# A change to a kernel

A Trainium2 kernel in raw Bass. Each change is traced through the code before it is run; then its result is given, and at the end why.

## The inputs

From the reference program:

~~~python
kernel_name = 'mk_vit_tower_d2_tok_img1024_r4_3e6fa6'
~~~

The reference program's inputs, by name, type and shape:

~~~text
x: float32 [16, 3, 112, 112]
L0_tok_W: float32 [256, 768]
L0_attn_Wq: float32 [256, 256]
L0_attn_Wk: float32 [256, 256]
L0_attn_Wv: float32 [256, 256]
L0_attn_Wb: float32 [256, 4]
L0_attn_conv_q: float32 [4, 256]
L0_attn_conv_k: float32 [4, 256]
L0_attn_conv_v: float32 [4, 256]
L0_attn_g_rms: float32 [64]
L0_attn_Wo: float32 [256, 256]
L0_attn_ln_g: float32 [256]
L0_attn_ln_b: float32 [256]
L0_ffn_wr: float32 [256, 8]
L0_ffn_br: float32 [8]
L0_ffn_w1: float32 [8, 256, 1024]
L0_ffn_b1: float32 [8, 1024]
L0_ffn_w2: float32 [8, 1024, 256]
L0_ffn_b2: float32 [8, 256]
L1_attn_norm_in_w: float32 [256]
L1_attn_conv_w: float32 [256, 1, 4]
L1_attn_conv_b: float32 [256]
L1_attn_q_w: float32 [256, 1024]
L1_attn_k_w: float32 [256, 1024]
L1_attn_v_w: float32 [256, 1024]
L1_attn_out_w: float32 [1024, 256]
L1_attn_alpha_w: float32 [256, 1024]
L1_attn_alpha_b: float32 [1024]
L1_attn_beta_w: float32 [256, 16]
L1_attn_beta_b: float32 [16]
L1_attn_head_norm_w: float32 [16, 64]
L1_attn_u1_w: float32 [256, 64]
L1_attn_u1_b: float32 [64]
L1_attn_u2_w: float32 [64, 256]
L1_attn_u2_b: float32 [256]
L1_attn_ff_norm_w: float32 [256]
L1_attn_ff_w1: float32 [256, 1024]
L1_attn_ff_w3: float32 [256, 1024]
L1_attn_ff_w2: float32 [1024, 256]
L1_ffn_w1: float32 [1024, 256]
L1_ffn_b1: float32 [1024]
L1_ffn_w2: float32 [256, 1024]
L1_ffn_b2: float32 [256]
~~~

## The kernel

This version passes the check below. Parts that the changes do not touch are left out, as marked.

~~~python
import concourse.bass as bass
from concourse import mybir
from contextlib import ExitStack
F32 = mybir.dt.float32
BF16 = mybir.dt.bfloat16
I32 = mybir.dt.int32
ALU = mybir.AluOpType
ACT = mybir.ActivationFunctionType
AX = mybir.AxisListType
P = 128
B, T, TP = 16, 49, 64
D, KT = 256, 2
BP, HB = B // 2, B // 2
HN = HB * T
PATCH, PK = 768, 6
E, FF, FT = 8, 1024, 8
# ... lines 17 to 33 stand in the diff
MASK, _at = {}, 0
for _name, _n in [("strict", T), ("upto", T), ("diag", T)] + [(f"level{h}", NSLOT) for h in LEVELS]:
# ... lines 36 to 42 stand in the diff
        def sb(name, cols, dt=F32):
            return ctx.enter_context(nc.sbuf_tensor(name, [P, cols], dt))
        def sem(name):
            return ctx.enter_context(nc.semaphore(name))
        par = sb("par", NPAR)
        con = sb("con", NCON)
# ... lines 49 to 55 stand in the diff
        work = sb("work", 4 * B * TP)
        WK = work[:, :].rearrange("p (s b t) -> p s b t", s=4, b=B)
        XC, SQ = WK[:, 0:2], WK[:, 2:4]
# ... lines 59 to 66 stand in the diff
            assert off + n <= AR, (off, n)
            return arena[:, off:off + n]
        PS = ctx.enter_context(nc.psum_tensor("PS", [P, 8, 512], F32))
        def bank(i, p=slice(0, P)):
            return PS[p, i, 0:HN].rearrange("p (b t) -> p b t", b=HB)
        def c(name):
            return con[:, CON[name][0]:CON[name][0] + CON[name][1]]
        def mask(name):
            return msk[:, MASK[name][0]:MASK[name][0] + MASK[name][1]]
        def pcol(name, j=0, p=slice(0, P)):
            return par[p, PAR[name][0] + j:PAR[name][0] + j + 1]
        def half(x, n, t0=0):
            if len(x.shape) == 3:
                return x[:, HB * n:HB * n + HB, t0:t0 + T]
            return x[:, :, HB * n:HB * n + HB, t0:t0 + T]
        def over(x, k):
            return x.unsqueeze(1).broadcast_to([x.shape[0], k] + list(x.shape[1:]))
        wb0 = small[:, 0:8].rearrange("p (k n) -> p k n", k=2)
# ... lines 85 to 91 stand in the diff
        TS0 = at(0, T * 2 * TP)
        WO0 = at(7776, KT * D).rearrange("p (k n) -> p k n", k=KT)
        CV = at(8288, 6 * B * 52).rearrange("p (j b t) -> p j b t", j=6, b=B)
        D0 = at(8288, H0 * BP * DH).rearrange("p (h b v) -> p h b v", h=H0, b=BP)
        OT0 = at(8288 + 2048, KT * B * T).rearrange("p (k b t) -> p k b t", k=KT, b=B)
        KQ = at(13280, 4 * B * TP).rearrange("p (g c b t) -> p g c b t", g=2, c=2, b=B)
        VF = at(17376, 2 * B * TP).rearrange("p (g b t) -> p g b t", g=2, b=B)
        NS0 = at(13280, T * 2 * T)
# ... lines 100 to 111 stand in the diff
        OT1 = at(12544, FT * B * T).rearrange("p (k b t) -> p k b t", k=FT, b=B)
        S0 = 12544 + 8192
        NS1 = at(S0, T * 2 * T)
        TS1 = at(S0 + T * 2 * T, T * 2 * TP)
# ... lines 116 to 118 left out
        QB = [at(S0 + i * big, big).rearrange("p (b t) -> p b t", b=B) for i in range(2)]
        KB = [at(S0 + (2 + i) * big, big).rearrange("p (b t) -> p b t", b=B) for i in range(2)]
        PB = [at(S0 + (4 + i) * big, big).rearrange("p (b t) -> p b t", b=B) for i in range(2)]
# ... lines 122 to 135 left out
        loads = {n: sem("loaded_" + n) for n in (
            "patches", "tok_w", "consts", "qkv0", "wo0", "v1", "out_w", "ff13", "ff2", "ffn1", "ffn2")}
        w_loaded = [sem(f"expert_loaded{i}") for i in range(2)]
        g_loaded = [sem(f"heads_loaded{i}") for i in range(2)]
        out_stored = sem("out_stored")
        zeroed = sem("zeroed")
        class Norm:
            s = {n: sem("norm_" + n) for n in
# ... lines 144 to 150 left out
            def pe(self, pe, wait):
                wait(pe)
                if self.center:
                    for n in range(2):
                        for k in range(KT):
                            m = nc.tensor.matmul(bank(n), c("mean"), half(self.src[:, k], n),
                                                 start=(k == 0), stop=(k == KT - 1))
                        m.then_inc(self.s["mean_summed"], 1)
                for n in range(2):
                    pe.wait_ge(self.s["squared"], self.v + n + 1)
                    for k in range(KT):
                        m = nc.tensor.matmul(bank(2 + n), c("mean"), half(SQ[:, k], n),
                                             start=(k == 0), stop=(k == KT - 1))
                    m.then_inc(self.s["var_summed"], 1)
            def act(self, act, wait=None):
# ... lines 166 to 172 left out
                for n in range(2):
                    act.wait_ge(self.s["var_summed"], self.v + n + 1)
                    nc.scalar.activation(sd[:, n], bank(2 + n), ACT.Sqrt,
                                         bias=c(self.eps)).then_inc(self.s["rooted"], 1)
# ... lines 177 to 199 left out
        def quantize(dve, x, tmp, man, emin, largest, s, base, dst, signed, final=None):
# ... lines 201 to 276 left out
                    nc.vector.tensor_tensor(rows_, rows_, tmp, ALU.subtract).then_inc(self.s["step"], 1)
# ... lines 278 to 339 left out
        class HeadNorm:
# ... lines 341 to 348 left out
            def act(self, act):
                self.wait(act)
                for j0 in range(0, self.n, self.grp):
# ... lines 352 to 357 left out
                    for j in js:
                        for n in range(2):
                            act.wait_ge(self.s["summed"], 2 * self.v + 2 * j + n + 1)
                            nc.scalar.activation(self.slot(j)[:, n * HN:(n + 1) * HN],
                                                 PS[:, 4 + (2 * j + n) % 4, 0:HN], ACT.Sqrt,
                                                 bias=c(self.eps), scale=1.0 / DH).then_inc(self.s["rooted"], 1)
            def pe(self, pe):
                for j in range(self.n):
                    pe.wait_ge(self.s["squared"], self.v + j + 1)
                    for n in range(2):
                        u = 2 * j + n
                        if u >= 4:
                            pe.wait_ge(self.s["rooted"], 2 * self.v + u - 3)
                        nc.tensor.matmul(PS[:, 4 + u % 4, 0:HN], c("heads"), self.slot(j)[:, n * HN:(n + 1) * HN],
                                         start=True, stop=True).then_inc(self.s["summed"], 1)
# ... lines 373 to 380 left out
        tok_mm, tok_kept = sem("tok_mm"), sem("tok_kept")
        ln_a = Norm(H, X, "eps5")
        proj0, proj0_kept = sem("proj0"), sem("proj0_kept")
        beta0_mm, beta0_kept = sem("beta0_mm"), sem("beta0_kept")
        conv0, silu0 = sem("conv0"), sem("silu0")
        qk_sq, qk_sum, qk_root, qk_inv, qk_done = [sem("qk0_" + x) for x in ("sq", "sum", "root", "inv", "done")]
        v0_turned, v0_kept = sem("v0_turned"), sem("v0_kept")
        pairs0_mm, pairs0_kept = sem("pairs0_mm"), sem("pairs0_kept")
        delta0 = Delta("d0", H0, A0, PT0, W0, A0, D0, OT0, NS0, TS0)
        hn0 = HeadNorm(OT0, 2, lambda j: pcol("g_rms"), "eps5",
                       lambda a: a.wait_ge(delta0.s["out_kept"], 4))
        wo_mm, wo_kept = sem("wo_mm"), sem("wo_kept")
# ... lines 393 to 401 stand in the diff
        b1_mm, b1_kept, v1_mm, v1_kept = sem("beta1_mm"), sem("beta1_kept"), sem("v1_mm"), sem("v1_kept")
        g_mm, g_kept, g_sq, g_sum, g_root, g_inv, g_norm = [
            sem("g_" + x) for x in ("mm", "kept", "squared", "summed", "rooted", "inverted", "normed")]
        lv_mm, lv_kept, lv_dec, lv_kd, lv_qd = [sem("level_" + x) for x in ("mm", "kept", "decays", "k", "q")]
        dg_mm = sem("diagonal_mm")
        delta1 = Delta("d1", H1, A1, PT1, W1, A1, D1, OT1, NS1, TS1)
        gate_mm, gate_act = sem("gate_mm"), sem("gate_act")
        hn1 = HeadNorm(OT1, FT, lambda j: pcol("head_norm", j), "eps6",
                       lambda a: a.wait_ge(delta1.s["out_kept"], 16))
        ow_mm, ow_kept = sem("ow_mm"), sem("ow_kept")
        rms_ff = Norm(X, None, "eps6", center=False)
        rff = sem("rms_ff_out")
        ff_mm, ff_silu, ff_g, ff_down, ff_res = [sem("ff_" + x) for x in ("mm", "silu", "gated", "down", "res")]
        ln_e = Norm(H, X, "eps5")
        wq_step, l_mm, l_relu, l_q, l_quant, l_down, fin = [
            sem("ffn_" + x) for x in ("wq", "mm", "relu", "step", "quantized", "down", "fin")]
        def wait_on(s, v):
            return lambda eng: eng.wait_ge(s, v)
# ... lines 420 to 428 left out
        def first_halves(h, tensors):
            if h <= 8:
                return [[x[:, :, 0:48].rearrange("p b (n c i) -> p b n c i", c=2, i=h)[:, :, :, 0] for x in tensors]]
            if h == 16:
                return [[x[:, :, 0:16] for x in tensors], [x[:, :, 32:48] for x in tensors]]
# ... lines 434 to 457 stand in the diff
                sp.dma_start(GW[g % 2], qka_w[g]).then_inc(g_loaded[g % 2], 16)
            sp.dma_start(OW, out_w).then_inc(loads["out_w"], 16)
            sp.wait_ge(delta1.s["delta_mm"], 2 * H1)
            sp.dma_start(FW13, ff_w13).then_inc(loads["ff13"], 16)
            sp.dma_start(FW2, ff_w2).then_inc(loads["ff2"], 16)
            sp.wait_ge(delta1.s["out_mm"], H1)
            sp.dma_start(LW1, ffn_w1).then_inc(loads["ffn1"], 16)
            sp.dma_start(LW2, ffn_w2).then_inc(loads["ffn2"], 16)
            for n in range(2):
                sp.wait_ge(fin, n + 1)
                for k in range(KT):
                    sp.dma_start(out[k * P:(k + 1) * P, HB * n:HB * n + HB, :], half(H[:, k], n)).then_inc(out_stored, 16)
# ... lines 470 to 482 stand in the diff
            for g in range(FT):
                PBg = PB[g % 2]
# ... lines 485 to 489 left out
                for l, h in enumerate(LEVELS):
                    if l:
# ... lines 492 to 501 left out
                        else:
                            nc.gpsimd.tensor_tensor(sv[:, :, :, 0], sv[:, :, :, 0],
                                                    pv[:, :, :, 1, q - 1:q].broadcast_to([P, B, n, q]),
                                                    ALU.mult).then_inc(lv_dec, 1)
# ... lines 506 to 528 left out
        def _(act):
            act.wait_ge(loads["consts"], 96)
            for u in range(4):
# ... lines 532 to 538 stand in the diff
                                     ACT.Copy).then_inc(proj0_kept, 1)
            act.wait_ge(beta0_mm, 1)
            nc.scalar.activation(beta_tok[:, 0:H0 * BP].rearrange("p (h b) -> p h b", h=H0),
# ... lines 542 to 555 left out
            delta0.act_out(act)
            delta0.act_apply(act)
# ... lines 558 to 577 stand in the diff
                act.wait_ge(conv1, 4 * (k + 1))
                nc.scalar.activation(Y[:, k, :, 0:T], Y[:, k, :, 0:T], ACT.Silu).then_inc(silu1, 1)
# ... lines 580 to 583 left out
            for g in range(FT):
# ... lines 585 to 589 left out
                for u in range(6):
                    cc, n = u // 2, u % 2
                    dst = (QB, KB, PB)[cc][g % 2]
                    act.wait_ge(g_mm, 6 * g + u + 1)
                    if cc < 2:
                        nc.scalar.activation(half(dst, n), bank(u % 4), ACT.Copy).then_inc(g_kept, 1)
# ... lines 596 to 598 left out
                        nc.scalar.activation(half(WK[:, cc], n), half(dst, n), ACT.Square).then_inc(g_sq, 1)
                    else:
                        nc.scalar.activation(half(dst, n), bank(u % 4), ACT.Sigmoid,
                                             bias=pcol("alpha_b", g)).then_inc(g_kept, 1)
                for u in range(4):
                    cc, n = u // 2, u % 2
                    act.wait_ge(g_sum, 4 * g + u + 1)
                    nc.scalar.activation(half(WK[:, cc], n), bank((2 + u) % 4), ACT.Sqrt).then_inc(g_root, 1)
            for n in range(2):
                act.wait_ge(gate_mm, n + 1)
                nc.scalar.activation(sd[0:DH, n], bank(5 + n, slice(0, DH)), ACT.Silu,
                                     bias=pcol("u1_b", 0, slice(0, DH))).then_inc(gate_act, 1)
            for u in range(4):
                act.wait_ge(gate_mm, 3 + u)
                nc.scalar.activation(half(Y[:, u // 2], u % 2), bank(7), ACT.Sigmoid,
                                     bias=pcol("u2_b", u // 2)).then_inc(gate_act, 1)
# ... lines 615 to 626 left out
            for f in range(FT):
# ... lines 628 to 630 left out
                nc.scalar.activation(QT[:, f % 2].rearrange("p (n x) -> p n x", n=2),
                                     PS[:, 4 + 2 * (f % 2):6 + 2 * (f % 2), 0:HN], ACT.Relu,
                                     bias=pcol("ffn_b1", f)).then_inc(l_relu, 1)
        @block.tensor
        def _(pe):
            pe.wait_ge(loads["tok_w"], 16)
            pe.wait_ge(loads["patches"], 16)
# ... lines 638 to 643 left out
            pe.wait_ge(loads["consts"], 96)
            ln_a.pe(pe, wait_on(tok_kept, 4))
            pe.wait_ge(loads["qkv0"], 16)
            for u in range(12):
# ... lines 648 to 650 left out
                    pe.wait_ge(proj0_kept, u - 3)
                for k in range(KT):
# ... lines 653 to 659 stand in the diff
                                         X[:, k, 2 * b:2 * b + 2].rearrange("p b t -> p (b t)"), wb0[:, k],
                                         start=(k == 0), stop=(k == KT - 1))
# ... lines 662 to 699 left out
            pe.wait_ge(loads["wo0"], 16)
# ... lines 701 to 709 left out
            for b in range(BP):
                for k in range(KT):
# ... lines 712 to 759 stand in the diff
                for k in range(KT):
# ... lines 761 to 767 stand in the diff
                b, n = u // 2, u % 2
                if u >= 4:
# ... lines 770 to 775 left out
            pe.wait_ge(v1_kept, 2 * BP)
# ... lines 777 to 901 left out
                    l_dn(f - 1)
            l_dn(FT - 1)
# ... lines 904 to 910 stand in the diff
            for j in range(6):
                dve.wait_ge(proj0_kept, 2 * (j + 1))
                conv(dve, dst0[j][:, :, 0:T], CV[:, j], taps[j // 2], TAPS * (j % 2), None, conv0, 4 * j)
            for j in range(4):
# ... lines 915 to 920 left out
                nc.vector.tensor_tensor(x, x, w, ALU.mult).then_inc(qk_done, 1)
            for b in range(BP):
                dve.wait_ge(v0_turned, b + 1)
                bt = beta_tok[:, 0:H0 * BP].rearrange("p (h b) -> p h b", h=H0)[:, :, b:b + 1]
                nc.vector.tensor_tensor(W0[:, b].rearrange("p (h v) -> p h v", h=H0),
                                        PS[:, b % 4, 0:D].rearrange("p (h v) -> p h v", h=H0),
                                        bt.broadcast_to([P, H0, DH]), ALU.mult).then_inc(v0_kept, 1)
            for u in range(4):
                g, q_ = u // 2, u % 2
                dve.wait_ge(pairs0_mm, u + 1)
                src = PS[:, 2 * (u % 2):2 * (u % 2) + 2, 0:8 * T].rearrange("p h (b c t) -> p h b c t", b=4, c=2)
# ... lines 932 to 943 left out
            for n in range(2):
                for k in range(KT):
                    y = half(Y[:, k], n)
                    dve.wait_ge(Norm.s["done"], ln_b.vc + n + 1)
                    nc.vector.tensor_scalar(y, y, pcol("ln_g", k), pcol("ln_b", k), ALU.mult, ALU.add).then_inc(aff, 1)
                dve.wait_ge(aff, 2 * (n + 1))
# ... lines 950 to 978 stand in the diff
                rms_in.dve_invert(dve, n)
                for k in range(KT):
                    nc.vector.scalar_tensor_tensor(XP1[:, k, HB * n:HB * n + HB, 3:52], half(X[:, k], n),
                                                   pcol("norm_in", k), sd[:, n], ALU.mult, ALU.mult).then_inc(cvw, 1)
            dve.wait_ge(cvw, 5)
# ... lines 984 to 990 stand in the diff
                bt = beta_tok[:, :].rearrange("p (h b) -> p h b", h=H1)[:, 8 * n:8 * n + 8, b:b + 1]
                nc.vector.tensor_tensor(W1[:, b, n * 512:(n + 1) * 512].rearrange("p (h v) -> p h v", h=8),
                                        PS[:, 4 + u % 4, :].rearrange("p (h v) -> p h v", h=8),
                                        bt.broadcast_to([P, 8, DH]), ALU.mult).then_inc(v1_kept, 1)
            def normalise(g):
                for u in range(4):
# ... lines 997 to 999 left out
                    nc.vector.tensor_scalar(w, w, 1e-6, None, ALU.add).then_inc(g_inv, 1)
# ... lines 1001 to 1004 left out
                    nc.vector.tensor_tensor(x, x, w, ALU.mult).then_inc(g_norm, 1)
# ... lines 1006 to 1019 left out
            def keep_level(g, l):
# ... lines 1021 to 1026 left out
                for cc, dst in enumerate((A1, PT1)):
                    for hd in range(2):
                        src = PS[:, pb + hd, 0:8 * 2 * ns].rearrange("p (b c s) -> p b c s", b=BP, c=2)[:, :, cc]
# ... lines 1030 to 1034 left out
            def keep_diagonal(g):
# ... lines 1036 to 1039 left out
                src = PS[:, pb:pb + 2, 0:HN].rearrange("p h (b t) -> p h b t", b=BP)
# ... lines 1041 to 1067 left out
                    nc.vector.scalar_tensor_tensor(half(SQ[:, k], n), half(X[:, k], n), pcol("ff_norm", k),
                                                   sd[:, n], ALU.mult, ALU.mult).then_inc(rff, 1)
            for f in range(FT):
                for n in range(2):
                    dve.wait_ge(ff_silu, 2 * f + n + 1)
                    g_ = G1[:, f % 3, n * HN:(n + 1) * HN]
                    nc.vector.tensor_tensor(g_, g_, PS[:, 5 + 2 * n, 0:HN], ALU.mult).then_inc(ff_g, 1)
            for n in range(2):
# ... lines 1076 to 1080 left out
                nc.vector.tensor_tensor(half(H, n), half(H, n), half(X, n), ALU.add).then_inc(ff_res, 1)
# ... lines 1082 to 1096 left out
            for n in range(2):
                z = half(Y, n)
                for k in range(KT):
                    nc.vector.tensor_scalar(z[:, k], PS[:, 2 * k + n, 0:HN].rearrange("p (b t) -> p b t", b=HB),
                                            pcol("ffn_b2", k), None, ALU.add).then_inc(l_q, 1)
# ... lines 1102 to 1104 left out
                nc.vector.tensor_tensor(half(H, n), half(H, n), z, ALU.add).then_inc(fin, 1)
# ... lines 1106 to 1108 left out
def _cols(np, v):
    v = v.reshape(-1, v.shape[-1] // P, P)
    return v.transpose(2, 0, 1).reshape(P, -1)
def _constants(np):
    c = np.zeros((P, NCON), np.float32)
    def put(name, x, rows=P):
        c[:rows, CON[name][0]:CON[name][0] + CON[name][1]] = x
    r = np.arange(P)
    put("mean", 1.0 / D)
    put("heads", (r[:, None] // DH == r[None] // DH))
    put("ident", np.eye(P))
# ... lines 1120 to 1127 stand in the diff
            for s, t in enumerate(toks):
                m[i, MASK[name][0] + s] = m[TP + i, MASK[name][0] + s] = f(i, t)
    mput("strict", lambda i, t: i < t, range(T))
# ... lines 1131 to 1136 left out
def kernel(**inputs):
# ... lines 1138 to 1143 left out
    patches = a["x"].reshape(B, 3, n, g, n, g).transpose(1, 3, 5, 0, 2, 4).reshape(PATCH, B * T)
    conv = lambda w: w.T.reshape(KT, P, TAPS).transpose(1, 0, 2).reshape(P, KT * TAPS)
    params = np.concatenate([
        conv(a["L0_attn_conv_q"]), conv(a["L0_attn_conv_k"]), conv(a["L0_attn_conv_v"]),
        np.concatenate([a["L0_attn_g_rms"]] * 2)[:, None], _cols(np, a["L0_attn_ln_g"]),
        _cols(np, a["L0_attn_ln_b"]), _cols(np, a["L1_attn_norm_in_w"]),
# ... lines 1150 to 1161 stand in the diff
    qka = np.stack([per(a["L1_attn_" + k]) for k in ("q_w", "k_w", "alpha_w")], axis=3)
    arrays = {
        "patches": _tiles(np, patches, PK), "tok_w": _tiles(np, a["L0_tok_W"].T, PK),
        "qkv0_w": np.concatenate([_tiles(np, a["L0_attn_W" + k], KT) for k in "qkv"], axis=2),
# ... lines 1166 to 1172 stand in the diff
        "ff_w2": _tiles(np, a["L1_attn_ff_w2"], FT), "ffn_w1": _tiles(np, a["L1_ffn_w1"].T, KT),
        "ffn_w2": _tiles(np, a["L1_ffn_w2"].T, FT).reshape(P, -1),
    }
    nc = bacc.Bacc("TRN2", target_bir_lowering=False, num_devices=1)
    maps, args = {}, []
    for name, x in arrays.items():
        x = np.ascontiguousarray(x)
        maps["in_" + name] = x
        args.append(nc.dram_tensor("in_" + name, x.shape, mybir.dt.from_np(x.dtype), kind="ExternalInput").ap())
# ... lines 1182 to 1185 left out
~~~

## The check

Each version is built for the chip and then run in the instruction-level simulator with its race detector on. The run must end, and the outputs must be finite and agree with the reference within bounds. A version can fail by a data race, a semaphore race, a deadlock, NaN or inf, wrong values, a read of memory that it has not written, or a refusal by the build. The simulator fills memory that was never written with NaN and refuses most reads of bytes that still belong to an earlier tile.

## Change 1, to the kernel above

~~~diff
--- before.py
+++ after.py
@@ -17,17 +17,18 @@
 H0, H1, DH = 4, 16, 64
 TAPS = 4
 LEVELS = (1, 2, 4, 8, 16, 32)
+NT = 14
 NSLOT = 24
 PAR, _at = {}, 0
 for _name, _n in (("convq", 8), ("convk", 8), ("convv", 8), ("g_rms", 1), ("ln_g", 2), ("ln_b", 2),
                   ("norm_in", 2), ("conv_w", 8), ("conv_b", 2), ("alpha_b", 8), ("head_norm", 8),
-                  ("u1_b", 1), ("u2_b", 2), ("ff_norm", 2), ("moe_b1", 64), ("ffn_b1", 8), ("ffn_b2", 2)):
+                  ("u1_b", 1), ("u2_b", 2), ("ff_norm", 2), ("ffn_b1", 8), ("ffn_b2", 2)):
     PAR[_name] = (_at, _n)
     _at += _n
 NPAR = _at
 CON, _at = {}, 0
 for _name, _n in (("mean", P), ("heads", P), ("ident", P), ("tie", E), ("eps5", 1), ("eps6", 1),
-                  ("ones_row", P), ("expert_rows", E * P)):
+                  ("ones", P), ("upto_rows", P), ("valid", 1), ("pad_rows", B // 2), ("sizes", 7), ("tiles", 14)):
     CON[_name] = (_at, _n)
     _at += _n
 NCON = _at
@@ -36,7 +37,7 @@
     MASK[_name] = (_at, _n)
     _at += _n
 NMASK = _at
-def tower(nc, patches, tok_w, qkv0_w, wo0, small_w, moe_w1, moe_w2, rows, params, consts, masks,
+def tower(nc, patches, tok_w, qkv0_w, wo0, small_w, moe_w1, moe_w2, moe_b1, moe_b2, rows, params, consts, masks,
           qka_w, v_w, out_w, u2_w, ff_w13, ff_w2, ffn_w1, ffn_w2, out):
     ctx = ExitStack()
     with ctx:
@@ -49,7 +50,7 @@
         msk = sb("msk", NMASK, I32)
         small = sb("small", 2 * (4 + 8 + 16 + 64))
         u2 = sb("u2", D)
-        row = sb("row", 8 + 16 + D)
+        row = sb("row", 8 + 16)
         H = sb("H", KT * B * TP)[:, :].rearrange("p (k b t) -> p k b t", k=KT, b=B)
         X = sb("X", KT * B * TP)[:, :].rearrange("p (k b t) -> p k b t", k=KT, b=B)
         Y = sb("Y", KT * B * TP)[:, :].rearrange("p (k b t) -> p k b t", k=KT, b=B)
@@ -59,8 +60,13 @@
         sd = sb("sd", 2 * HN)[:, :].rearrange("p (n b t) -> p n b t", n=2, b=HB)
         beta_sys = sb("beta_sys", P)[:, :].rearrange("p (c t) -> p c t", c=2)
         beta_tok = sb("beta_tok", P)
-        sc = sb("sc", 4 * BP * E)[:, :].rearrange("p (s b e) -> p s b e", s=4, b=BP)
-        scm = sb("scm", 2 * BP)[:, :].rearrange("p (s b) -> p s b", s=2)
+        sc = sb("sc", 7 * BP * E)[:, :].rearrange("p (s b e) -> p s b e", s=7, b=BP)
+        scm = sb("scm", 6 * BP)[:, :].rearrange("p (s b) -> p s b", s=6)
+        cmp = sb("cmp", NT * E)
+        place = sb("place", 2 * BP + NT, I32)
+        scatter_row, gather_row, tile_expert = place[:, 0:BP], place[:, BP:2 * BP], place[:, 2 * BP:]
+        by_expert = nc.dram_tensor("by_expert", [NT * P + BP * P, D], F32, kind="Internal").ap()
+        answers = nc.dram_tensor("answers", [NT * P, D], F32, kind="Internal").ap()
         AR = 35000
         arena = sb("arena", AR)
         def at(off, n):
@@ -85,7 +91,7 @@
         wr = small[:, 8:24].rearrange("p (k n) -> p k n", k=2)
         wb1 = small[:, 24:56].rearrange("p (k n) -> p k n", k=2)
         u1 = small[:, 56:184].rearrange("p (k n) -> p k n", k=2)
-        br_row, bb_row, b2_rows = row[0:1, 0:8], row[0:1, 8:24], row[0:E, 24:24 + D]
+        br_row, bb_row = row[0:1, 0:8], row[0:1, 8:24]
         XP = at(0, PK * B * T).rearrange("p (k n) -> p k n", k=PK)
         TW = at(4704, PK * D).rearrange("p (k n) -> p k n", k=PK)
         QW = at(6240, KT * 3 * D).rearrange("p (k n) -> p k n", k=KT)
@@ -100,12 +106,18 @@
         W0 = at(19424, BP * D).rearrange("p (b n) -> p b n", b=BP)
         A0 = at(21472, H0 * BP * T).rearrange("p (h b t) -> p h b t", h=H0, b=BP)
         PT0 = at(23040, H0 * BP * T).rearrange("p (h b t) -> p h b t", h=H0, b=BP)
-        MK = at(0, E * B * T).rearrange("p (e n) -> p e n", e=E)
-        G = at(8288, 3 * B * T).rearrange("p (s n) -> p s n", s=3)
-        OHT = at(8288 + 3 * B * T, B * TP).rearrange("p (b t) -> p b t", b=B)
+        XTOK = at(0, BP * D).rearrange("p (b n) -> p b n", b=BP)
+        XS = at(4096, 3 * D).rearrange("p (s n) -> p s n", s=3)
+        XT = at(4864, 2 * KT * P).rearrange("p (s k n) -> p s k n", s=2, k=KT)
+        G = at(5376, 2 * FT * P).rearrange("p (s f n) -> p s f n", s=2, f=FT)
+        YS = at(7424, 2 * D).rearrange("p (s n) -> p s n", s=2)
+        YG = at(8288, BP * D).rearrange("p (b n) -> p b n", b=BP)
         MW = [at(24608 + 4096 * i, 4096) for i in range(2)]
         MW1 = [w[:, 0:2048].rearrange("p (k n) -> p k n", k=KT) for w in MW]
         MW2 = [w[:, 2048:4096].rearrange("p (f n) -> p f n", f=FT) for w in MW]
+        MB1 = [at(32800 + 8 * i, 8) for i in range(2)]
+        MB2 = [at(32816 + D * i, D) for i in range(2)]
+        ZR = at(24608, NT * D)
         A1 = at(0, H1 * BP * T).rearrange("p (h b t) -> p h b t", h=H1, b=BP)
         PT1 = at(6272, H1 * BP * T).rearrange("p (h b t) -> p h b t", h=H1, b=BP)
         W1 = at(12544, BP * H1 * DH).rearrange("p (b n) -> p b n", b=BP)
@@ -393,9 +405,12 @@
         ln_b = Norm(Y, Y, "eps5")
         aff, res0 = sem("ln_affine"), sem("residual0")
         ln_c = Norm(H, X, "eps5")
-        sc_mm, sc_step, oh_turned, oh_kept, mk_mm, mk_kept = [
-            sem("route_" + x) for x in ("mm", "step", "turned", "kept", "mask_mm", "mask_kept")]
-        up_mm, gelu, masked, down_mm, moe_res = [sem("moe_" + x) for x in ("up", "gelu", "masked", "down", "res")]
+        sc_mm, sc_step, ranks_mm, x_turned, x_kept, cleared, scattered = [sem("route_" + x) for x in (
+            "scores", "step", "ranks", "turned", "x_kept", "cleared", "scattered")]
+        xs_loaded = [sem(f"rows_loaded{i}") for i in range(3)]
+        xt_mm, xt_kept, up_mm, gelu, down_mm, y_kept, stored, gathered, y_turned, moe_res = [
+            sem("moe_" + x) for x in ("rows_turned", "rows_kept", "up", "gelu", "down", "kept", "stored",
+                                      "gathered", "turned", "res")]
         ln_d = Norm(H, X, "eps5")
         rms_in = Norm(X, None, "eps6", center=False)
         cvw, conv1, silu1 = sem("conv1_in"), sem("conv1"), sem("silu1")
@@ -434,24 +449,92 @@
             return [[x[:, :, 0:32] for x in tensors]]
         def slots_of(h):
             return NSLOT if h <= 8 else 17
+        def one(x):
+            return x.rearrange("e p n -> (e p) n") if len(x.shape) == 3 else \
+                x.rearrange("e p k n -> (e p) k n") if len(x.shape) == 4 else x
+        def rep_b(x):
+            return x.unsqueeze(1).broadcast_to([P, BP, E])
+        def ranks():
+            return nc.vector.tensor_copy(sc[:, 4], PS[:, 5, 0:BP * E].rearrange("p (b e) -> p b e", b=BP))
+        tt, ts = nc.vector.tensor_tensor, nc.vector.tensor_scalar
+        n_tiles, tiles_upto, base = scm[:, 2], scm[:, 3], scm[:, 4]
+        c7 = cmp[:, 0:E * 7].rearrange("p (e j) -> p e j", e=E)
+        c14 = cmp[:, :].rearrange("p (j e) -> p j e", j=NT)
+        route = [
+            lambda: nc.vector.tensor_copy(sc[:, 0], PS[:, 4, 0:BP * E].rearrange("p (b e) -> p b e", b=BP)),
+            lambda: nc.vector.tensor_reduce(scm[:, 0], sc[:, 0], AX.X, ALU.max),
+            lambda: tt(sc[:, 1], sc[:, 0], scm[:, 0].unsqueeze(2).broadcast_to([P, BP, E]), ALU.is_equal),
+            lambda: tt(sc[:, 2], sc[:, 1], rep_b(c("tie")), ALU.mult),
+            lambda: nc.vector.tensor_reduce(scm[:, 1], sc[:, 2], AX.X, ALU.max),
+            lambda: tt(sc[:, 3], sc[:, 2], scm[:, 1].unsqueeze(2).broadcast_to([P, BP, E]), ALU.is_equal),
+            lambda: ts(sc[:, 3], sc[:, 3], c("valid"), None, ALU.mult),
+            ranks,
+            lambda: nc.vector.tensor_copy(sc[:, 5], PS[:, 5, BP * E:2 * BP * E].rearrange("p (b e) -> p b e", b=BP)),
+            lambda: tt(sc[:, 4], sc[:, 4], sc[:, 5], ALU.subtract)]
+        for _b in range(1, BP):
+            route.append(lambda b=_b: tt(sc[:, 5, b], sc[:, 5, b], sc[:, 5, b - 1], ALU.add))
+        route += [
+            lambda: tt(c7, sc[:, 5, BP - 1].unsqueeze(2).broadcast_to([P, E, 7]),
+                       c("sizes").unsqueeze(1).broadcast_to([P, E, 7]), ALU.is_gt),
+            lambda: nc.vector.tensor_reduce(n_tiles, c7, AX.X, ALU.add),
+            lambda: nc.vector.tensor_tensor_scan(tiles_upto, c("ones")[:, 0:E], n_tiles, 0.0, ALU.mult, ALU.add),
+            lambda: tt(base, tiles_upto, n_tiles, ALU.subtract),
+            lambda: ts(base, base, float(P), None, ALU.mult),
+            lambda: tt(sc[:, 4], sc[:, 4], sc[:, 5], ALU.add),
+            lambda: tt(sc[:, 4], sc[:, 4], rep_b(base), ALU.add),
+            lambda: tt(sc[:, 4], sc[:, 4], sc[:, 3], ALU.mult),
+            lambda: nc.vector.tensor_reduce(scm[:, 5], sc[:, 4], AX.X, ALU.add),
+            lambda: ts(scm[:, 5], scm[:, 5], 1.0, c("valid"), ALU.subtract, ALU.mult),
+            lambda: tt(scm[:, 5], scm[:, 5], c("pad_rows"), ALU.add),
+            lambda: nc.vector.tensor_copy(scatter_row, scm[:, 5]),
+            lambda: ts(gather_row, scm[:, 5], float(NT * P - 1), None, ALU.min),
+            lambda: tt(c14, c("tiles").unsqueeze(2).broadcast_to([P, NT, E]),
+                       tiles_upto.unsqueeze(1).broadcast_to([P, NT, E]), ALU.is_ge),
+            lambda: nc.vector.tensor_reduce(sc[:, 6].rearrange("p b e -> p (b e)")[:, 0:NT], c14, AX.X, ALU.add),
+            lambda: ts(tile_expert, sc[:, 6].rearrange("p b e -> p (b e)")[:, 0:NT], float(E - 1), None, ALU.min)]
+        N_ROUTE = len(route)
+        def keep_answers(dve, j):
+            dve.wait_ge(down_mm, j + 1)
+            if j >= 2:
+                dve.wait_ge(stored, 16 * (j - 1))
+            nc.vector.tensor_copy(YS[:, j % 2], PS[:, 2 + j % 2, 0:D]).then_inc(y_kept, 1)
         block = ctx.enter_context(nc.Block())
         @block.sync
         def _(sp):
             sp.dma_start(TW, tok_w).then_inc(loads["tok_w"], 16)
             sp.dma_start(XP, patches).then_inc(loads["patches"], 16)
             for dst, src in ((par[:, :], params), (con[:, :], consts), (msk[:, :], masks),
-                             (small[:, :], small_w), (u2[:, :], u2_w), (row[:, :], rows)):
+                             (small[:, :], small_w), (u2[:, :], u2_w), (row[0:1, :], rows)):
                 sp.dma_start(dst, src).then_inc(loads["consts"], 16)
             sp.dma_start(QW, qkv0_w).then_inc(loads["qkv0"], 16)
             sp.dma_start(WO0, wo0).then_inc(loads["wo0"], 16)
-            for e in range(E):
-                if e >= 2:
-                    sp.wait_ge(down_mm, FT * (e - 1))
-                sp.dma_start(MW1[e % 2], moe_w1[e]).then_inc(w_loaded[e % 2], 16)
-                sp.dma_start(MW2[e % 2], moe_w2[e]).then_inc(w_loaded[e % 2], 16)
+            sp.wait_ge(zeroed, 1)
+            sp.dma_start(by_expert[0:NT * P].rearrange("(j p) n -> p j n", p=P),
+                         ZR.rearrange("p (j n) -> p j n", j=NT)).then_inc(cleared, 16)
             for g in range(2):
                 sp.dma_start(GW[g], qka_w[g]).then_inc(g_loaded[g % 2], 16)
-            sp.wait_ge(down_mm, FT * E)
+            sp.wait_ge(sc_step, N_ROUTE)
+            sp.wait_ge(cleared, 16)
+            def load_expert(j):
+                e = sp.value_load(tile_expert[0:1, j:j + 1], min_val=0, max_val=E - 1)
+                for dst, src in ((MW1[j % 2], moe_w1), (MW2[j % 2], moe_w2), (MB1[j % 2], moe_b1),
+                                 (MB2[j % 2][0:1], moe_b2)):
+                    sp.dma_start(dst, one(src[bass.ds(e, 1)])).then_inc(w_loaded[j % 2], 16)
+            def load_rows(j):
+                sp.dma_start(XS[:, j % 3], by_expert[j * P:(j + 1) * P, :]).then_inc(xs_loaded[j % 3], 16)
+            load_expert(0)
+            load_expert(1)
+            sp.wait_ge(scattered, 16 * BP)
+            for j in range(3):
+                load_rows(j)
+            for j in range(NT):
+                sp.wait_ge(y_kept, j + 1)
+                sp.dma_start(answers[j * P:(j + 1) * P, :], YS[:, j % 2]).then_inc(stored, 16)
+                if j + 2 < NT:
+                    load_expert(j + 2)
+                if j + 3 < NT:
+                    sp.wait_ge(xt_mm, j + 1)
+                    load_rows(j + 3)
             sp.dma_start(VW, v_w).then_inc(loads["v1"], 16)
             for g in range(2, FT):
                 sp.wait_ge(g_mm, 6 * (g - 1))
@@ -470,13 +553,24 @@
             sp.wait_ge(out_stored, 64)
         @block.gpsimd
         def _(pool):
+            nc.gpsimd.memset(ZR, 0.0).then_inc(zeroed, 1)
             for x in (CV, KQ, VF):
                 nc.gpsimd.memset(x, 0.0).then_inc(zeroed, 1)
             for x in (X, Y, A0, PT0):
                 nc.gpsimd.memset(x, 0.0).then_inc(zeroed, 1)
             pool.wait_ge(proj0, 12)
             delta0.pool(pool)
-            pool.wait_ge(moe_res, 2)
+            pool.wait_ge(sc_step, N_ROUTE)
+            pool.wait_ge(cleared, 16)
+            for b in range(BP):
+                pool.wait_ge(x_kept, b + 1)
+                pool.indirect_dma_start(by_expert, bass.IndirectOffsetOnAxis(scatter_row[:, b:b + 1], 0),
+                                        XTOK[:, b], None).then_inc(scattered, 16)
+            pool.wait_ge(stored, 16 * NT)
+            for b in range(BP):
+                pool.indirect_dma_start(YG[:, b], None, answers,
+                                        bass.IndirectOffsetOnAxis(gather_row[:, b:b + 1], 0)).then_inc(gathered, 16)
+            pool.wait_ge(moe_res, BP)
             for x in (A1, PT1, KI[0], KI[1]):
                 nc.gpsimd.memset(x, 0.0).then_inc(zeroed, 1)
             pool.wait_ge(v1_kept, 2 * BP)
@@ -532,7 +626,7 @@
                 act.wait_ge(tok_mm, u + 1)
                 nc.scalar.activation(half(H[:, u // 2], u % 2), bank(u), ACT.Copy).then_inc(tok_kept, 1)
             ln_a.act(act)
-            act.wait_ge(zeroed, 1)
+            act.wait_ge(zeroed, 2)
             for u in range(12):
                 act.wait_ge(proj0, u + 1)
                 nc.scalar.activation(CV[:, u // 2, HB * (u % 2):HB * (u % 2) + HB, 3:52], bank(4 + u % 4),
@@ -558,20 +652,18 @@
             hn0.act(act)
             ln_b.act(act)
             ln_c.act(act)
-            act.wait_ge(oh_turned, 2)
-            nc.scalar.activation(OHT[0:E].rearrange("p b t -> p (b t)"),
-                                 PS[0:E, 5:7, :].rearrange("p k n -> p (k n)"), ACT.Copy).then_inc(oh_kept, 1)
-            for u in range(2 * E):
-                act.wait_ge(mk_mm, u + 1)
-                nc.scalar.activation(MK[:, u // 2, (u % 2) * HN:(u % 2) * HN + HN], PS[:, 4 + u % 4, 0:HN],
-                                     ACT.Copy).then_inc(mk_kept, 1)
-            for u in range(E * FT):
-                act.wait_ge(up_mm, u + 1)
-                if u >= 3:
-                    act.wait_ge(down_mm, u - 2)
-                nc.scalar.activation(G[:, u % 3].rearrange("p (n x) -> p n x", n=2),
-                                     PS[:, 4 + 2 * (u % 2):6 + 2 * (u % 2), 0:HN], ACT.Gelu,
-                                     bias=pcol("moe_b1", u)).then_inc(gelu, 1)
+            for b in range(BP):
+                act.wait_ge(x_turned, b + 1)
+                nc.scalar.activation(XTOK[:, b], PS[:, b % 4, 0:D], ACT.Copy).then_inc(x_kept, 1)
+            for j in range(NT):
+                act.wait_ge(w_loaded[j % 2], 64 * (j // 2 + 1))
+                if j >= 2:
+                    act.wait_ge(down_mm, j - 1)
+                for f in range(FT):
+                    if f % 4 == 0:
+                        act.wait_ge(up_mm, 2 * j + f // 4 + 1)
+                    nc.scalar.activation(G[:, j % 2, f], PS[:, 4 + 2 * (j % 2) + f // 4, (f % 4) * P:(f % 4 + 1) * P],
+                                         ACT.Gelu, bias=MB1[j % 2][:, f:f + 1]).then_inc(gelu, 1)
             ln_d.act(act)
             rms_in.act(act, wait_on(Norm.s["done"], ln_d.vc + 2))
             for k in range(KT):
@@ -653,7 +745,7 @@
                     m = nc.tensor.matmul(bank(4 + u % 4), QW[:, k, j * P:(j + 1) * P], half(X[:, k], n),
                                          start=(k == 0), stop=(k == KT - 1))
                 m.then_inc(proj0, 1)
-            pe.wait_ge(zeroed, 7)
+            pe.wait_ge(zeroed, 8)
             for b in range(BP):
                 for k in range(KT):
                     m = nc.tensor.matmul(PS[:, 0, b * H0:(b + 1) * H0],
@@ -712,48 +804,66 @@
                     nc.tensor.matmul(PS[:, 4, b * E:(b + 1) * E],
                                      X[:, k, 2 * b:2 * b + 2].rearrange("p b t -> p (b t)"), wr[:, k],
                                      start=(k == 0), stop=False)
-                m = nc.tensor.matmul(PS[:, 4, b * E:(b + 1) * E], c("ones_row")[0:1], br_row, start=False, stop=True)
+                m = nc.tensor.matmul(PS[:, 4, b * E:(b + 1) * E], c("ones")[0:1], br_row, start=False, stop=True)
             m.then_inc(sc_mm, 1)
-            pe.wait_ge(sc_step, 6)
             for b in range(BP):
-                m = nc.tensor.transpose(PS[0:E, 5 + b // 4, (b % 4) * P:(b % 4 + 1) * P], sc[:, 3, b], c("ident"))
-                if b % 4 == 3:
-                    m.then_inc(oh_turned, 1)
-            pe.wait_ge(oh_kept, 1)
-            for u in range(2 * E):
-                if u >= 4:
-                    pe.wait_ge(mk_kept, u - 3)
-                nc.tensor.matmul(bank(4 + u % 4), c("expert_rows")[0:E, (u // 2) * P:(u // 2 + 1) * P],
-                                 half(OHT[0:E], u % 2), start=True, stop=True).then_inc(mk_mm, 1)
-            for u in range(4):
-                nc.tensor.matmul(bank(u), b2_rows[:, (u // 2) * P:(u // 2 + 1) * P], half(OHT[0:E], u % 2),
-                                 start=True, stop=False)
-            pe.wait_ge(mk_kept, 2 * E)
-            def up(u):
-                e, f = u // FT, u % FT
-                if f == 0:
-                    pe.wait_ge(w_loaded[e % 2], 32 * (e // 2 + 1))
-                if u >= 2:
-                    pe.wait_ge(gelu, u - 1)
-                for n in range(2):
+                if b >= 4:
+                    pe.wait_ge(x_kept, b - 3)
+                for k in range(KT):
+                    m = nc.tensor.transpose(PS[:, b % 4, k * P:(k + 1) * P],
+                                            X[:, k, 2 * b:2 * b + 2].rearrange("p b t -> p (b t)"), c("ident"))
+                m.then_inc(x_turned, 1)
+            pe.wait_ge(sc_step, 7)
+            for i, name in enumerate(("upto_rows", "ones")):
+                m = nc.tensor.matmul(PS[:, 5, i * BP * E:(i + 1) * BP * E], c(name),
+                                     sc[:, 3].rearrange("p b e -> p (b e)"), start=True, stop=True)
+            m.then_inc(ranks_mm, 1)
+            pe.wait_ge(x_kept, BP)
+            def turn(j):
+                pe.wait_ge(xs_loaded[j % 3], 16 * (j // 3 + 1))
+                if j >= 2:
+                    pe.wait_ge(xt_kept, j - 1)
+                for k in range(KT):
+                    m = nc.tensor.transpose(PS[:, j % 2, k * P:(k + 1) * P], XS[:, j % 3, k * P:(k + 1) * P], c("ident"))
+                m.then_inc(xt_mm, 1)
+            def up(j):
+                pe.wait_ge(w_loaded[j % 2], 64 * (j // 2 + 1))
+                pe.wait_ge(xt_kept, j + 1)
+                if j >= 2:
+                    pe.wait_ge(gelu, FT * (j - 1))
+                for f in range(FT):
                     for k in range(KT):
-                        m = nc.tensor.matmul(bank(4 + 2 * (u % 2) + n), MW1[e % 2][:, k, f * P:(f + 1) * P],
-                                             half(X[:, k], n), start=(k == 0), stop=(k == KT - 1))
-                m.then_inc(up_mm, 1)
-            def down(u):
-                e, f = u // FT, u % FT
-                pe.wait_ge(masked, u + 1)
-                for v in range(4):
-                    m = nc.tensor.matmul(PS[:, v, 0:HN], MW2[e % 2][:, f, (v // 2) * P:(v // 2 + 1) * P],
-                                         G[:, u % 3, (v % 2) * HN:(v % 2) * HN + HN],
-                                         start=False, stop=(u == E * FT - 1))
+                        m = nc.tensor.matmul(PS[:, 4 + 2 * (j % 2) + f // 4, (f % 4) * P:(f % 4 + 1) * P],
+                                             MW1[j % 2][:, k, f * P:(f + 1) * P], XT[:, j % 2, k],
+                                             start=(k == 0), stop=(k == KT - 1))
+                    if f % 4 == 3:
+                        m.then_inc(up_mm, 1)
+            def down(j):
+                if j >= 2:
+                    pe.wait_ge(y_kept, j - 1)
+                nc.tensor.matmul(PS[:, 2 + j % 2, 0:D], c("ones")[0:1], MB2[j % 2][0:1], start=True, stop=False)
+                for f in range(FT):
+                    pe.wait_ge(gelu, FT * j + f + 1)
+                    m = nc.tensor.matmul(PS[:, 2 + j % 2, 0:D], G[:, j % 2, f], MW2[j % 2][:, f],
+                                         start=False, stop=(f == FT - 1))
                 m.then_inc(down_mm, 1)
-            for u in range(E * FT):
-                up(u)
-                if u:
-                    down(u - 1)
-            down(E * FT - 1)
-            ln_d.pe(pe, wait_on(moe_res, 2))
+            pe.wait_ge(sc_step, N_ROUTE)
+            turn(0)
+            for j in range(NT):
+                up(j)
+                if j + 1 < NT:
+                    turn(j + 1)
+                if j:
+                    down(j - 1)
+            down(NT - 1)
+            pe.wait_ge(gathered, 16 * BP)
+            for b in range(BP):
+                if b >= 4:
+                    pe.wait_ge(moe_res, b - 3)
+                for k in range(KT):
+                    m = nc.tensor.transpose(PS[:, 4 + b % 4, k * P:(k + 1) * P], YG[:, b, k * P:(k + 1) * P], c("ident"))
+                m.then_inc(y_turned, 1)
+            ln_d.pe(pe, wait_on(moe_res, BP))
             rms_in.pe(pe, wait_on(Norm.s["done"], ln_d.vc + 2))
             pe.wait_ge(silu1, 2)
             for b in range(BP):
@@ -761,7 +871,7 @@
                     nc.tensor.matmul(PS[:, 0, b * H1:(b + 1) * H1],
                                      Y[:, k, 2 * b:2 * b + 2].rearrange("p b t -> p (b t)"), wb1[:, k],
                                      start=(k == 0), stop=False)
-                m = nc.tensor.matmul(PS[:, 0, b * H1:(b + 1) * H1], c("ones_row")[0:1], bb_row, start=False, stop=True)
+                m = nc.tensor.matmul(PS[:, 0, b * H1:(b + 1) * H1], c("ones")[0:1], bb_row, start=False, stop=True)
             m.then_inc(b1_mm, 1)
             pe.wait_ge(loads["v1"], 16)
             for u in range(2 * BP):
@@ -904,7 +1014,7 @@
         @block.vector
         def _(dve):
             dve.wait_ge(loads["consts"], 96)
-            dve.wait_ge(zeroed, 7)
+            dve.wait_ge(zeroed, 8)
             ln_a.dve(dve)
             taps = ("convq", "convk", "convv")
             dst0 = [KQ[:, 0, 1], KQ[:, 1, 1], KQ[:, 0, 0], KQ[:, 1, 0], VF[:, 0], VF[:, 1]]
@@ -950,29 +1060,26 @@
                 nc.vector.tensor_tensor(half(H, n), half(H, n), half(Y, n), ALU.add).then_inc(res0, 1)
             ln_c.dve(dve)
             dve.wait_ge(sc_mm, 1)
-            nc.vector.tensor_copy(sc[:, 0], PS[:, 4, 0:BP * E].rearrange("p (b e) -> p b e", b=BP)).then_inc(sc_step, 1)
-            dve.wait_ge(sc_step, 1)
-            nc.vector.tensor_reduce(scm[:, 0], sc[:, 0], AX.X, ALU.max).then_inc(sc_step, 1)
-            dve.wait_ge(sc_step, 2)
-            nc.vector.tensor_tensor(sc[:, 1], sc[:, 0], scm[:, 0].unsqueeze(2).broadcast_to([P, BP, E]), ALU.is_equal) \
-                .then_inc(sc_step, 1)
-            dve.wait_ge(sc_step, 3)
-            nc.vector.tensor_tensor(sc[:, 2], sc[:, 1], c("tie").unsqueeze(1).broadcast_to([P, BP, E]), ALU.mult) \
-                .then_inc(sc_step, 1)
-            dve.wait_ge(sc_step, 4)
-            nc.vector.tensor_reduce(scm[:, 1], sc[:, 2], AX.X, ALU.max).then_inc(sc_step, 1)
-            dve.wait_ge(sc_step, 5)
-            nc.vector.tensor_tensor(sc[:, 3], sc[:, 2], scm[:, 1].unsqueeze(2).broadcast_to([P, BP, E]), ALU.is_equal) \
-                .then_inc(sc_step, 1)
-            dve.wait_ge(mk_kept, 2 * E)
-            for u in range(E * FT):
-                dve.wait_ge(gelu, u + 1)
-                nc.vector.tensor_tensor(G[:, u % 3], G[:, u % 3], MK[:, u // FT], ALU.mult).then_inc(masked, 1)
-            dve.wait_ge(down_mm, E * FT)
-            for n in range(2):
-                nc.vector.tensor_tensor(half(H, n), half(H, n),
-                                        PS[:, n:n + 3:2, 0:HN].rearrange("p k (b t) -> p k b t", b=HB), ALU.add) \
-                    .then_inc(moe_res, 1)
+            for i, step in enumerate(route):
+                if i:
+                    dve.wait_ge(sc_step, i)
+                if step is ranks:
+                    dve.wait_ge(ranks_mm, 1)
+                step().then_inc(sc_step, 1)
+            for j in range(NT):
+                dve.wait_ge(xt_mm, j + 1)
+                if j >= 2:
+                    dve.wait_ge(up_mm, 2 * (j - 1))
+                nc.vector.tensor_copy(XT[:, j % 2].rearrange("p k n -> p (k n)"), PS[:, j % 2, 0:D]).then_inc(xt_kept, 1)
+                if j:
+                    keep_answers(dve, j - 1)
+            keep_answers(dve, NT - 1)
+            for b in range(BP):
+                dve.wait_ge(y_turned, b + 1)
+                h = H[:, :, 2 * b:2 * b + 2, 0:T]
+                nc.vector.tensor_tensor(
+                    h, h, PS[:, 4 + b % 4, 0:D].rearrange("p (k c t) -> p k c t", k=KT, c=2)[:, :, :, 0:T],
+                    ALU.add).then_inc(moe_res, 1)
             ln_d.dve(dve)
             nc.vector.memset(XP1[:, :, :, 0:3], 0.0).then_inc(cvw, 1)
             for n in range(2):
@@ -984,7 +1091,7 @@
             for k in range(KT):
                 conv(dve, Y[:, k, :, 0:T], XP1[:, k], "conv_w", TAPS * k, pcol("conv_b", k), conv1, 4 * k)
             dve.wait_ge(b1_kept, 1)
-            dve.wait_ge(zeroed, 11)
+            dve.wait_ge(zeroed, 12)
             for u in range(2 * BP):
                 b, n = u // 2, u % 2
                 dve.wait_ge(v1_mm, u + 1)
@@ -1120,8 +1227,13 @@
     put("tie", E - np.arange(E))
     put("eps5", 1e-5)
     put("eps6", 1e-6)
-    put("ones_row", 1.0)
-    put("expert_rows", np.repeat(np.eye(E), P, axis=1), E)
+    put("ones", 1.0)
+    put("upto_rows", r[:, None] <= r[None])
+    valid = (r % TP < T)[:, None]
+    put("valid", valid)
+    put("pad_rows", (1 - valid) * (NT * P + r[:, None] + P * np.arange(BP)))
+    put("sizes", P * np.arange(7))
+    put("tiles", np.arange(NT))
     m = np.zeros((P, NMASK), np.int32)
     def mput(name, f, toks):
         for i in range(T):
@@ -1150,12 +1262,11 @@
         conv(a["L1_attn_conv_w"].reshape(D, TAPS).T), _cols(np, a["L1_attn_conv_b"]),
         _cols(np, a["L1_attn_alpha_b"]), _cols(np, a["L1_attn_head_norm_w"].reshape(-1)),
         np.concatenate([a["L1_attn_u1_b"]] * 2)[:, None], _cols(np, a["L1_attn_u2_b"]),
-        _cols(np, a["L1_attn_ff_norm_w"]), _cols(np, a["L0_ffn_b1"]), _cols(np, a["L1_ffn_b1"]),
+        _cols(np, a["L1_attn_ff_norm_w"]), _cols(np, a["L1_ffn_b1"]),
         _cols(np, a["L1_ffn_b2"])], axis=1)
     small = np.concatenate([_tiles(np, a[k], KT).reshape(P, -1) for k in
                             ("L0_attn_Wb", "L0_ffn_wr", "L1_attn_beta_w", "L1_attn_u1_w")], axis=1)
-    rows = np.zeros((P, 8 + 16 + D), np.float32)
-    rows[0, 0:8], rows[0, 8:24], rows[0:E, 24:] = a["L0_ffn_br"], a["L1_attn_beta_b"], a["L0_ffn_b2"]
+    rows = np.concatenate([a["L0_ffn_br"], a["L1_attn_beta_b"]])[None]
     u2 = np.concatenate([a["L1_attn_u2_w"]] * 2)
     consts, masks = _constants(np)
     per = lambda w: w.reshape(KT, P, FT, P)
@@ -1166,7 +1277,7 @@
         "wo0": _tiles(np, a["L0_attn_Wo"], KT), "small_w": small,
         "moe_w1": a["L0_ffn_w1"].reshape(E, KT, P, FF).transpose(0, 2, 1, 3),
         "moe_w2": a["L0_ffn_w2"].reshape(E, FT, P, D).transpose(0, 2, 1, 3),
-        "rows": rows, "params": params, "consts": consts, "masks": masks,
+        "moe_b1": a["L0_ffn_b1"].reshape(E, FT, P).transpose(0, 2, 1), "moe_b2": a["L0_ffn_b2"], "rows": rows, "params": params, "consts": consts, "masks": masks,
         "qka_w": qka.transpose(2, 1, 0, 3, 4), "v_w": _tiles(np, a["L1_attn_v_w"], KT),
         "out_w": _tiles(np, a["L1_attn_out_w"], FT), "u2_w": u2,
         "ff_w13": np.stack([_tiles(np, a["L1_attn_ff_w1"], KT), _tiles(np, a["L1_attn_ff_w3"], KT)], axis=2),
~~~

### Trace

1. Hunks, in order.
   - Constants: NT=14. `moe_b1` leaves PAR. CON gains `ones`, `upto_rows`, `valid`, `pad_rows`, `sizes`, `tiles` and loses `ones_row` and `expert_rows`.
   - Signature: `moe_b1` and `moe_b2` become inputs. `row` is 24 wide.
   - Buffers: `sc` 7 slots, `scm` 6, `cmp`, int `place`, DRAM `by_expert` and `answers`.
   - Arena: XTOK, XS, XT, G, YS, YG, MB1, MB2, ZR.
   - Semaphores: `cleared`, `scattered`, `xs_loaded[3]`, `xt_*`, `y_kept`, `stored`, `gathered`, `y_turned`.
   - `route` list and `keep_answers`.
   - Sync: clear, expert loads by register, row loads, answer stores.
   - Pool: ZR memset, scatter, gather.
   - ACT: XTOK copies, Gelu per tile. PE: turn/up/down and final transposes. DVE: route loop, tile loop, residual. `zeroed` counts rise by one.
   - Host arrays follow.

2. Space. PAR falls by 64 columns, CON from 1546 to 680, `row` by 256. `sc` grows by 192, `scm` by 32, `cmp` adds 112, `place` 30. The total shrinks, so no sum is needed.

3. `zeroed`. The order is ZR, CV, KQ, VF, X, Y, A0, PT0, so value 1 is ZR, 2 includes CV and 8 is all. ACT waits 2 before writing CV; PE and DVE wait 8; four later memsets make 12. ZR is 24608..28192 and PT0 ends at 23040+1568=24608, so they do not meet. MW[0] reuses ZR, and `sp.wait_ge(cleared, 16)` precedes `load_expert(0)`. Closed.

4. Arena. XTOK 0..4096, XS ..4864, XT ..5376, G ..7424, YS ..7936, YG 8288..10336: mutually disjoint. YS touches old WO0 (7776..8288), whose matmuls precede `res0` and hence ln_c. MB1 and MB2 occupy 32800..33328. The definition of GW is left out, so whether it touches MB2 cannot be read.

5. Route. PE waits `sc_step` 7, which is after index 6 (the `valid` multiply). `ranks` is index 7 and waits `ranks_mm`. Every step waits for its predecessor, so same-engine reads are covered. Arithmetic: 784 tokens over 8 experts need at most 13 tiles, within 14. `sizes` reaches 768, enough for a count of 784. Rank minus own total plus running total plus base gives a 1-based row, then `ts(scm[:, 5], scm[:, 5], 1.0, c("valid"), ...)` makes it 0-based. Padding goes to distinct rows from 1841 to 2815, inside NT*P+BP*P=2816. Gather rows are capped at 1791, which tile 13 stores. `tile_expert` is capped at 7. Values and bounds hold.

6. Scatter order. Pool waits `cleared` 16, `sc_step` N_ROUTE and `x_kept` b+1. SP waits `scattered` 16*8 before `load_rows`. That is the full count, so mixed increments do no harm. Destination rows are unique, and padding rows are never read back. Closed on addresses.

7. PSUM. x_turned uses banks 0-3, with `x_kept` b-3 before reuse. Scores sit in bank 4 and ranks in bank 5, both read before N_ROUTE. Turn uses banks 0/1, down 2/3, up 4-7. For j=2, up waits `gelu` 8 (tile 0 read), down waits `y_kept` 1, turn waits `xt_kept` 1. In a shared up bank each f finishes its start/stop pair before the next start, so cleared bits hurt no open group. ACT reads a bank only after `up_mm` 2j+f//4+1, following its fourth f. Closed.

8. Deadlock question: does turn(3) wait on something behind itself? PE order is turn 0, up 0, turn 1, up 1, turn 2, down 0, up 2, turn 3, down 1. turn(3) needs load_rows(3), which SP issues after `y_kept` 1 and `xt_mm` 1. down(0) precedes turn(3), and DVE reaches keep_answers(0) after the XT copy of tile 1. up(2) needs load_expert(2), also after `y_kept` 1. Last trip: j=13, down(12), down(13), with no later load. No cycle.

9. Load semaphores. `w_loaded[j % 2]` takes four DMAs, 64 per use. The next use of that slot follows `y_kept`, hence the consumption that waited for the full 64. `xs_loaded[j % 3]`: load_rows(3) reuses slot 0 after `xt_mm` 1, which follows the wait for 16. Each semaphore has one generation in flight. Closed.

10. `stored`. SP does `sp.dma_start(answers[...], YS[:, j % 2]).then_inc(stored, 16)` for every j on one semaphore. DVE does `if j >= 2: dve.wait_ge(stored, 16 * (j - 1))` before overwriting YS[j%2]. Are two stores outstanding at that wait?
    - keep_answers(0) and keep_answers(1) have no `stored` wait. They make `y_kept` 1 and 2.
    - SP issues store 0, then load_expert(2), then `xt_mm` 1, load_rows(3), `y_kept` 2, store 1. None of these waits for store 0 to land.
    - keep_answers(2) waits `stored` >= 16 and rewrites YS[0], the source of store 0. Store 1 can already be in flight, adding to the same count.

11. Does queue order save it? Both come from SP. The Trainium skill's DMA page says that completion is not FIFO per issuing engine and that the 16 counts come from engines finishing independently. It warns that a wait for 16·(k+1) can pass early when two in-flight DMAs share one semaphore. A store-1 share on a fast engine may therefore stand in for a missing store-0 share, and the value 16 does not identify store 0.

12. Middle trip, j=7: the wait is 96, meaning stores 0..5. Store 6 may be in flight, since it was issued after `y_kept` 7. Same ambiguity. Last trip, j=13: the wait is 192 with store 12 possibly outstanding. The pool's `stored` 16*NT is a full count and is sound. No other wait on DVE orders YS[j%2] against store j-2: `down_mm` concerns PE only.

13. Remaining places. YG transposes wait `gathered` 128, full. Banks 4-7 are guarded by `moe_res` b-3, and the last down is behind the last gelu. A1/PT1 memsets wait `moe_res` 8, after YG is read. VW loads after `y_kept` 14, so the experts are done. `value_load` reads `tile_expert` after N_ROUTE.

14. Forecast. Addresses, routing values, banks and progress trace clean. The one fault that stands is `stored`: its partial waits can be met by increments of two different stores, from keep_answers(2) to keep_answers(13). The consequent overwrite of YS is secondary, because the ambiguous wait comes first. A semaphore race is expected; the doubt is how the checker treats two stores on one queue, and the unseen place of GW.

Verdict before the run: it fails with a semaphore race (chance of passing: 27 in 100).

### Result

The version passed the check.

## Why change 1 passed

A near version failed with a semaphore race:

~~~text
SemaphoreRace: PE (I-3003) waits for semaphore $180 moe_gathered >= 16, which can be met by Pool (I-551) (incremented it to 16) and also by Pool (I-572) (incremented it to 128): on hardware the wait may pass after either.
~~~

From that version to this one:

~~~diff
--- before.py
+++ after.py
@@ -857,6 +857,6 @@
                     down(j - 1)
             down(NT - 1)
+            pe.wait_ge(gathered, 16 * BP)
             for b in range(BP):
-                pe.wait_ge(gathered, 16 * (b + 1))
                 if b >= 4:
                     pe.wait_ge(moe_res, b - 3)
~~~

The result rests on the `gathered` count. Pool issues eight gathers, each with `.then_inc(gathered, 16)` and no wait between them. PE then does `pe.wait_ge(gathered, 16 * BP)`, 128, before the first transpose of YG. 128 is the sum of all eight increments, so only the arrival of every gather can meet it.

The near version waited `16 * (b + 1)` inside the loop. Its message says that >= 16 can be met by Pool (I-551), at 16, and also by Pool (I-572), at 128. These are likely the first and the eighth gather. Hoisting the wait to the total removes that ambiguity. The rule comes from the message, and the Trainium skill's DMA page agrees: transfers sharing one semaphore can fill a partial count early.

One partial wait remains: `dve.wait_ge(stored, 16 * (j - 1))` before YS is rewritten. At j=2, no wait on `stored` separates store 0 from store 1, but other printed waits do. SP issues load_expert(2) after store 0, `up(2)` waits for its full `w_loaded` count, `down(1)` follows `up(2)` on PE, and SP issues store 1 only after `y_kept` 2, which follows `down(1)`. The DMA page says that completion is not FIFO per issuing engine, but also that a semaphore increment lands only after every earlier write from the same DMA engine. The store and the MW1 load both span 128 partitions, so by that page each uses all 16 engines, and the load's full count covers store 0. Likely this chain is why the checker accepted the wait; no message shows that, and a chip was not run. The other new DMA waits take full counts per generation.

The trace in hindsight. Steps 10 to 12 went wrong, and the forecast of step 14 rests on them. Their counts (16, 96, 192) are right, and no line of SP waits on `stored` between two stores. But step 8 had already noted that up(2) needs load_expert(2), and step 10 did not carry this over. `y_kept` j follows the full landing of load_expert(j), which SP issued behind store j-2, so by the DMA page's ordering of semaphore increments store j-2 has landed before store j-1 is issued. Step 11 used only the page's warning and not that ordering. Step 12's "No other wait on DVE orders YS[j%2] against store j-2" is false, since `down_mm` carries this chain.

Step 13 gave `gathered` 128 the correct reason, "full", but only in passing, although it is the wait that the near version failed on.

Step 5 is also false in one number: "at most 13 tiles". Eight experts can each hold one token past a multiple of 128; 8 + 6*128 = 776 tokens, within 784, need 14 tiles. NT = 14 still suffices, exactly, so the verdict there does not change. Step 4 gives XTOK as 0..4096, but BP*D is 2048, so it ends at 2048; the regions stay disjoint.

To carry over. When several indirect DMAs from Pool share one semaphore with no wait between them, check that a consumer waits for the total. For a partial wait on plain DMAs of one SP queue, look for an order that puts the later store's increments after the wait or after the increments it counts, such as a full-count wait on a later load over all 16 engines that lies between the two stores.
